# Double-buffered first/second-layer direct outputs with a one-chunk-late reduction, and re-placed rounded slots

A Trainium2 kernel in raw Bass, reviewed for correctness before it was run.

## The reference

~~~python
import numpy as np
import jax
import jax.numpy as jnp
def _softmax(x, axis=-1):
    return jax.nn.softmax(x, axis=axis)
def _gelu(x):
    return jax.nn.gelu(x, approximate=True)
def _silu(x):
    return jax.nn.silu(x)
def _sigmoid(x):
    return jax.nn.sigmoid(x)
def _layernorm(x, axis=-1, eps=1e-05):
    m = jnp.mean(x, axis=axis, keepdims=True)
    v = jnp.var(x, axis=axis, keepdims=True)
    return (x - m) / jnp.sqrt(v + eps)
def _scatter_add(tgt, idx, src, axis=0):
    return tgt.at[idx].add(src)
def _segment_sum(src, seg, n):
    return jax.ops.segment_sum(src, seg, n)
kernel_name = 'mk_dlrm_tower_d1_rec_r8_8b07ad'
def setup_inputs(seed: int=0):
    np.random.seed(seed)
    _w = jnp.asarray
    def _rec_inputs():
        import jax
        import jax.numpy as jnp
        _tk = jax.random.key(seed)
        dense_ctx = jax.random.normal(jax.random.fold_in(_tk, 190), (2048, 16), jnp.float32)
        ids = jnp.stack([jax.random.randint(jax.random.fold_in(_tk, 200 + f), (2048,), 0, v, jnp.int32) for f, v in enumerate([12500, 1250, 125000, 1000, 125000, 12500, 12500, 1250, 1250, 1000, 1000, 1000, 1000, 1250, 1250, 1000, 125000, 12500, 1250, 1250, 12500, 125000, 125000, 1000, 1250, 1000, 1000, 1000, 1000, 12500, 12500, 1000, 1000, 12500, 125000, 125000, 1250, 1000, 125000])], axis=1)
        tbl_0 = 0.05 * jax.random.normal(jax.random.fold_in(_tk, 500 + 0), (12500, 16), jnp.float32)
        tbl_1 = 0.05 * jax.random.normal(jax.random.fold_in(_tk, 500 + 1), (1250, 16), jnp.float32)
        tbl_2 = 0.05 * jax.random.normal(jax.random.fold_in(_tk, 500 + 2), (125000, 16), jnp.float32)
        tbl_3 = 0.05 * jax.random.normal(jax.random.fold_in(_tk, 500 + 3), (1000, 16), jnp.float32)
        tbl_4 = 0.05 * jax.random.normal(jax.random.fold_in(_tk, 500 + 4), (125000, 16), jnp.float32)
        tbl_5 = 0.05 * jax.random.normal(jax.random.fold_in(_tk, 500 + 5), (12500, 16), jnp.float32)
        tbl_6 = 0.05 * jax.random.normal(jax.random.fold_in(_tk, 500 + 6), (12500, 16), jnp.float32)
        tbl_7 = 0.05 * jax.random.normal(jax.random.fold_in(_tk, 500 + 7), (1250, 16), jnp.float32)
        tbl_8 = 0.05 * jax.random.normal(jax.random.fold_in(_tk, 500 + 8), (1250, 16), jnp.float32)
        tbl_9 = 0.05 * jax.random.normal(jax.random.fold_in(_tk, 500 + 9), (1000, 16), jnp.float32)
        tbl_10 = 0.05 * jax.random.normal(jax.random.fold_in(_tk, 500 + 10), (1000, 16), jnp.float32)
        tbl_11 = 0.05 * jax.random.normal(jax.random.fold_in(_tk, 500 + 11), (1000, 16), jnp.float32)
        tbl_12 = 0.05 * jax.random.normal(jax.random.fold_in(_tk, 500 + 12), (1000, 16), jnp.float32)
        tbl_13 = 0.05 * jax.random.normal(jax.random.fold_in(_tk, 500 + 13), (1250, 16), jnp.float32)
        tbl_14 = 0.05 * jax.random.normal(jax.random.fold_in(_tk, 500 + 14), (1250, 16), jnp.float32)
        tbl_15 = 0.05 * jax.random.normal(jax.random.fold_in(_tk, 500 + 15), (1000, 16), jnp.float32)
        tbl_16 = 0.05 * jax.random.normal(jax.random.fold_in(_tk, 500 + 16), (125000, 16), jnp.float32)
        tbl_17 = 0.05 * jax.random.normal(jax.random.fold_in(_tk, 500 + 17), (12500, 16), jnp.float32)
        tbl_18 = 0.05 * jax.random.normal(jax.random.fold_in(_tk, 500 + 18), (1250, 16), jnp.float32)
        tbl_19 = 0.05 * jax.random.normal(jax.random.fold_in(_tk, 500 + 19), (1250, 16), jnp.float32)
        tbl_20 = 0.05 * jax.random.normal(jax.random.fold_in(_tk, 500 + 20), (12500, 16), jnp.float32)
        tbl_21 = 0.05 * jax.random.normal(jax.random.fold_in(_tk, 500 + 21), (125000, 16), jnp.float32)
        tbl_22 = 0.05 * jax.random.normal(jax.random.fold_in(_tk, 500 + 22), (125000, 16), jnp.float32)
        tbl_23 = 0.05 * jax.random.normal(jax.random.fold_in(_tk, 500 + 23), (1000, 16), jnp.float32)
        tbl_24 = 0.05 * jax.random.normal(jax.random.fold_in(_tk, 500 + 24), (1250, 16), jnp.float32)
        tbl_25 = 0.05 * jax.random.normal(jax.random.fold_in(_tk, 500 + 25), (1000, 16), jnp.float32)
        tbl_26 = 0.05 * jax.random.normal(jax.random.fold_in(_tk, 500 + 26), (1000, 16), jnp.float32)
        tbl_27 = 0.05 * jax.random.normal(jax.random.fold_in(_tk, 500 + 27), (1000, 16), jnp.float32)
        tbl_28 = 0.05 * jax.random.normal(jax.random.fold_in(_tk, 500 + 28), (1000, 16), jnp.float32)
        tbl_29 = 0.05 * jax.random.normal(jax.random.fold_in(_tk, 500 + 29), (12500, 16), jnp.float32)
        tbl_30 = 0.05 * jax.random.normal(jax.random.fold_in(_tk, 500 + 30), (12500, 16), jnp.float32)
        tbl_31 = 0.05 * jax.random.normal(jax.random.fold_in(_tk, 500 + 31), (1000, 16), jnp.float32)
        tbl_32 = 0.05 * jax.random.normal(jax.random.fold_in(_tk, 500 + 32), (1000, 16), jnp.float32)
        tbl_33 = 0.05 * jax.random.normal(jax.random.fold_in(_tk, 500 + 33), (12500, 16), jnp.float32)
        tbl_34 = 0.05 * jax.random.normal(jax.random.fold_in(_tk, 500 + 34), (125000, 16), jnp.float32)
        tbl_35 = 0.05 * jax.random.normal(jax.random.fold_in(_tk, 500 + 35), (125000, 16), jnp.float32)
        tbl_36 = 0.05 * jax.random.normal(jax.random.fold_in(_tk, 500 + 36), (1250, 16), jnp.float32)
        tbl_37 = 0.05 * jax.random.normal(jax.random.fold_in(_tk, 500 + 37), (1000, 16), jnp.float32)
        tbl_38 = 0.05 * jax.random.normal(jax.random.fold_in(_tk, 500 + 38), (125000, 16), jnp.float32)
        _rk = jax.random.fold_in(_tk, 7)
        W_top1 = 0.0606339 * jax.random.normal(jax.random.fold_in(_tk, 801), (272, 512), jnp.float32)
        W_top2 = 0.0441942 * jax.random.normal(jax.random.fold_in(_tk, 802), (512, 256), jnp.float32)
        W_top3 = 0.0625 * jax.random.normal(jax.random.fold_in(_tk, 803), (256, 1), jnp.float32)
        b_top1 = jnp.zeros((512,), jnp.float32)
        b_top2 = jnp.zeros((256,), jnp.float32)
        return (dense_ctx, ids, tbl_0, tbl_1, tbl_2, tbl_3, tbl_4, tbl_5, tbl_6, tbl_7, tbl_8, tbl_9, tbl_10, tbl_11, tbl_12, tbl_13, tbl_14, tbl_15, tbl_16, tbl_17, tbl_18, tbl_19, tbl_20, tbl_21, tbl_22, tbl_23, tbl_24, tbl_25, tbl_26, tbl_27, tbl_28, tbl_29, tbl_30, tbl_31, tbl_32, tbl_33, tbl_34, tbl_35, tbl_36, tbl_37, tbl_38, W_top1, b_top1, W_top2, b_top2, W_top3)
    dense_ctx, ids, tbl_0, tbl_1, tbl_2, tbl_3, tbl_4, tbl_5, tbl_6, tbl_7, tbl_8, tbl_9, tbl_10, tbl_11, tbl_12, tbl_13, tbl_14, tbl_15, tbl_16, tbl_17, tbl_18, tbl_19, tbl_20, tbl_21, tbl_22, tbl_23, tbl_24, tbl_25, tbl_26, tbl_27, tbl_28, tbl_29, tbl_30, tbl_31, tbl_32, tbl_33, tbl_34, tbl_35, tbl_36, tbl_37, tbl_38, W_top1, b_top1, W_top2, b_top2, W_top3 = _rec_inputs()
    def _L0_rec_setup():
        import jax, jax.numpy as jnp
        import numpy as np
        B, F0, D = (256, 39, 16)
        LAYER_SIZES = [128, 128, 128]
        key = jax.random.key(seed)
        ks = jax.random.split(key, 1 + 2 * len(LAYER_SIZES))
        inputs = jax.random.normal(ks[0], (B, F0, D), dtype=jnp.float32)
        out = {'inputs': inputs}
        field_nums = [F0]
        for i, size in enumerate(LAYER_SIZES):
            fk = field_nums[-1]
            fan_in = F0 * fk
            scale = np.sqrt(2.0 / (fan_in + size)).astype(np.float32)
            out[f'w{i}'] = jax.random.normal(ks[1 + 2 * i], (F0, fk, size), dtype=jnp.float32) * scale
            out[f'b{i}'] = jnp.zeros((size,), dtype=jnp.float32)
            field_nums.append(size // 2)
        return out
    _L0_rec_all = _L0_rec_setup()
    _L0_rec_in = {k: v for k, v in _L0_rec_all.items() if k in ('w0', 'w1', 'w2', 'b0', 'b1', 'b2')}
    del _L0_rec_all
    return {'dense_ctx': dense_ctx, 'ids': ids, 'tbl_0': tbl_0, 'tbl_1': tbl_1, 'tbl_2': tbl_2, 'tbl_3': tbl_3, 'tbl_4': tbl_4, 'tbl_5': tbl_5, 'tbl_6': tbl_6, 'tbl_7': tbl_7, 'tbl_8': tbl_8, 'tbl_9': tbl_9, 'tbl_10': tbl_10, 'tbl_11': tbl_11, 'tbl_12': tbl_12, 'tbl_13': tbl_13, 'tbl_14': tbl_14, 'tbl_15': tbl_15, 'tbl_16': tbl_16, 'tbl_17': tbl_17, 'tbl_18': tbl_18, 'tbl_19': tbl_19, 'tbl_20': tbl_20, 'tbl_21': tbl_21, 'tbl_22': tbl_22, 'tbl_23': tbl_23, 'tbl_24': tbl_24, 'tbl_25': tbl_25, 'tbl_26': tbl_26, 'tbl_27': tbl_27, 'tbl_28': tbl_28, 'tbl_29': tbl_29, 'tbl_30': tbl_30, 'tbl_31': tbl_31, 'tbl_32': tbl_32, 'tbl_33': tbl_33, 'tbl_34': tbl_34, 'tbl_35': tbl_35, 'tbl_36': tbl_36, 'tbl_37': tbl_37, 'tbl_38': tbl_38, 'W_top1': W_top1, 'b_top1': b_top1, 'W_top2': W_top2, 'b_top2': b_top2, 'W_top3': W_top3, 'L0_rec_w0': _L0_rec_in['w0'], 'L0_rec_w1': _L0_rec_in['w1'], 'L0_rec_w2': _L0_rec_in['w2'], 'L0_rec_b0': _L0_rec_in['b0'], 'L0_rec_b1': _L0_rec_in['b1'], 'L0_rec_b2': _L0_rec_in['b2']}
def reference(dense_ctx, ids, tbl_0, tbl_1, tbl_2, tbl_3, tbl_4, tbl_5, tbl_6, tbl_7, tbl_8, tbl_9, tbl_10, tbl_11, tbl_12, tbl_13, tbl_14, tbl_15, tbl_16, tbl_17, tbl_18, tbl_19, tbl_20, tbl_21, tbl_22, tbl_23, tbl_24, tbl_25, tbl_26, tbl_27, tbl_28, tbl_29, tbl_30, tbl_31, tbl_32, tbl_33, tbl_34, tbl_35, tbl_36, tbl_37, tbl_38, W_top1, b_top1, W_top2, b_top2, W_top3, L0_rec_w0, L0_rec_w1, L0_rec_w2, L0_rec_b0, L0_rec_b1, L0_rec_b2):
    import jax
    import jax.numpy as jnp
    def _L0_rec_ref(inputs, w0, w1, w2, b0, b1, b2):
        import jax, jax.numpy as jnp
        import numpy as np
        B, F0, D = (256, 39, 16)
        LAYER_SIZES = [128, 128, 128]
        x0 = inputs
        xk = inputs
        params = [(w0, b0), (w1, b1), (w2, b2)]
        n_layers = len(params)
        direct = []
        for idx, (W, b) in enumerate(params):
            z = jnp.einsum('bhd,bkd,hks->bsd', x0, xk, W) + b[None, :, None]
            z = jax.nn.relu(z)
            if idx != n_layers - 1:
                half = z.shape[1] // 2
                xk = z[:, :half, :]
                direct.append(z[:, half:, :])
            else:
                direct.append(z)
        logit = jnp.sum(jnp.concatenate(direct, axis=1), axis=-1)
        return logit
    e = jnp.stack([tbl_0[ids[:, 0]], tbl_1[ids[:, 1]], tbl_2[ids[:, 2]], tbl_3[ids[:, 3]], tbl_4[ids[:, 4]], tbl_5[ids[:, 5]], tbl_6[ids[:, 6]], tbl_7[ids[:, 7]], tbl_8[ids[:, 8]], tbl_9[ids[:, 9]], tbl_10[ids[:, 10]], tbl_11[ids[:, 11]], tbl_12[ids[:, 12]], tbl_13[ids[:, 13]], tbl_14[ids[:, 14]], tbl_15[ids[:, 15]], tbl_16[ids[:, 16]], tbl_17[ids[:, 17]], tbl_18[ids[:, 18]], tbl_19[ids[:, 19]], tbl_20[ids[:, 20]], tbl_21[ids[:, 21]], tbl_22[ids[:, 22]], tbl_23[ids[:, 23]], tbl_24[ids[:, 24]], tbl_25[ids[:, 25]], tbl_26[ids[:, 26]], tbl_27[ids[:, 27]], tbl_28[ids[:, 28]], tbl_29[ids[:, 29]], tbl_30[ids[:, 30]], tbl_31[ids[:, 31]], tbl_32[ids[:, 32]], tbl_33[ids[:, 33]], tbl_34[ids[:, 34]], tbl_35[ids[:, 35]], tbl_36[ids[:, 36]], tbl_37[ids[:, 37]], tbl_38[ids[:, 38]]], axis=1)
    z = _L0_rec_ref(e, L0_rec_w0, L0_rec_w1, L0_rec_w2, L0_rec_b0, L0_rec_b1, L0_rec_b2)
    z = z.reshape(z.shape[0], -1)
    h = jnp.concatenate([z, dense_ctx], axis=1)
    h = jnp.maximum(h @ W_top1 + b_top1, 0.0)
    h = jnp.maximum(h @ W_top2 + b_top2, 0.0)
    y = h @ W_top3
    return y
_drawn_inputs = setup_inputs
def setup_inputs(seed=0):
    import zlib
    import numpy as np
    out = dict(_drawn_inputs(seed))
    spreads = {'b_top1': (0.0, 2.0),
     'b_top2': (0.0, 2.0),
     'L0_rec_b0': (0.0, 0.343),
     'L0_rec_b1': (0.0, 0.524),
     'L0_rec_b2': (0.0, 0.8)}
    factors = {'tbl_0': 8.0,
     'tbl_1': 8.0,
     'tbl_2': 8.0,
     'tbl_3': 8.0,
     'tbl_4': 8.0,
     'tbl_5': 8.0,
     'tbl_6': 8.0,
     'tbl_7': 8.0,
     'tbl_8': 8.0,
     'tbl_9': 8.0,
     'tbl_10': 8.0,
     'tbl_11': 8.0,
     'tbl_12': 8.0,
     'tbl_13': 8.0,
     'tbl_14': 8.0,
     'tbl_15': 8.0,
     'tbl_16': 8.0,
     'tbl_17': 8.0,
     'tbl_18': 8.0,
     'tbl_19': 8.0,
     'tbl_20': 8.0,
     'tbl_21': 8.0,
     'tbl_22': 8.0,
     'tbl_23': 8.0,
     'tbl_24': 8.0,
     'tbl_25': 8.0,
     'tbl_26': 8.0,
     'tbl_27': 8.0,
     'tbl_28': 8.0,
     'tbl_29': 8.0,
     'tbl_30': 8.0,
     'tbl_31': 8.0,
     'tbl_32': 8.0,
     'tbl_33': 8.0,
     'tbl_34': 8.0,
     'tbl_35': 8.0,
     'tbl_36': 8.0,
     'tbl_37': 8.0,
     'tbl_38': 8.0,
     'L0_rec_w0': 8.0,
     'L0_rec_w1': 6.252,
     'L0_rec_w2': 4.773,
     'dense_ctx': 8.0}
    for name, (base, spread) in spreads.items():
        noise = np.random.default_rng([zlib.crc32(name.encode()), seed]).standard_normal(out[name].shape)
        drawn = base * np.exp(spread * noise) if base else spread * noise
        out[name] = jnp.asarray(drawn.astype(out[name].dtype))
    for name, factor in factors.items():
        out[name] = (out[name] * factor).astype(out[name].dtype)
    return out
~~~

## The kernel before

This version passed the check below.

~~~python
import concourse.bass as bass
from concourse import mybir
from contextlib import ExitStack
F32 = mybir.dt.float32
I32 = mybir.dt.int32
F32R = mybir.dt.float32r
ALU = mybir.AluOpType
ACT = mybir.ActivationFunctionType
AXIS = mybir.AxisListType
B, F, D, P = 2048, 39, 16, 128
S = 128
HALF = S // 2
GROUPS = B // P
CHUNKS = 4
CB = P // CHUNKS
N = CB * D
DIAG = 3
T0 = 7
R0 = DIAG * F
R0_LAST = 2 * F
TX = 20
WRAP = 20
RING = 6
SL0, SLX = (T0 + 1) // 2, TX // 2
SLC = SL0 + 2 * SLX
COLS = B * D
HALF_SLOT = 2
SPLIT_SLOTS = (1, 4, 7)
SPLIT_RING = 2
assert all(b - a >= RING for a, b in zip(SPLIT_SLOTS, SPLIT_SLOTS[SPLIT_RING:]))
SLOT_TILES = [(2 * k, 2 * k + 1) for k in range(SLX - 1)]
SLOT_TILES.insert(HALF_SLOT, (TX - 2, TX - 1))
SPLIT_TILES = [t for k in SPLIT_SLOTS for t in SLOT_TILES[k]]
PLAIN_TILES = [t for t in range(TX - 1) if t not in SPLIT_TILES]
SPLITS = len(SPLIT_TILES) + 1
ROUNDED_SLOTS = sorted((HALF_SLOT,) + SPLIT_SLOTS)
ROUNDED = len(ROUNDED_SLOTS)
EARLY = sum(k < RING for k in ROUNDED_SLOTS)
SUB_LAG = 2
X0_DIAG_DMAS, X0_PAIRS_DMAS, ST_DMAS = 2 * DIAG, 3, 4
RAW_DMAS, WEIGHT_DMAS, TOP_DMAS = 4, 8, 6
H1, H2, DENSE = 512, 256, 16
NB = 512
def top_order():
    steps = []
    for n in range(B // NB + 1):
        if n < B // NB:
            steps += [("h1", n, m) for m in range(H1 // P)]
        if n > 0:
            steps += [("h2", n - 1, m) for m in range(H2 // P)] + [("y", n - 1, 0)]
    return steps
TOP_ORDER = top_order()
TOP_STEPS = len(TOP_ORDER)
def last_h1(n):
    return TOP_ORDER.index(("h1", n, H1 // P - 1)) + 1
def build(nc, tables, ids, dense_t, w0f, w0s, w1, w2, b0, b1, b2, wt1, bt1, wt2, bt2, wt3, out):
    xt = nc.dram_tensor("x0_transposed", [F + WRAP, COLS], F32, kind="Internal").ap()
    ctx = ExitStack()
    with ctx:
        def sb(name, shape, dt=F32):
            return ctx.enter_context(nc.sbuf_tensor(name, shape, dt))
        def ps(name):
            return ctx.enter_context(nc.psum_tensor(name, [P, N], F32))
        def sem(name):
            return ctx.enter_context(nc.semaphore(name))
        x0_pairs = [sb(f"x0_pairs{i}", [P, TX, N]) for i in range(2)]
        x0_diag = sb("x0_diag", [P, T0 + 1, N])
        prod = sb("prod", [P, RING, 2, N])
        prod_hi = sb("prod_hi", [P, SPLIT_RING, 2, N], F32R)
        prod_lo = sb("prod_lo", [P, SPLIT_RING, 2, N], F32R)
        half_parts = sb("half_parts", [P, N], F32R)
        xk1 = sb("xk1", [P, N])
        xk2 = sb("xk2", [P, N])
        direct01 = sb("direct01", [P, N])
        direct2 = sb("direct2", [P, N])
        logit01 = sb("logit01", [P, B])
        logit2 = sb("logit2", [P, CB + B])
        idx = sb("idx", [P, F], I32)
        emb = sb("emb", [P, F * D])
        stage = sb("stage", [P, CHUNKS, D // 2, CB])
        ident = sb("ident", [P, P])
        w0_sb = sb("w0_sb", [P, T0, S])
        w_plain = [sb(f"w{n}_plain", [P, len(PLAIN_TILES), S]) for n in (1, 2)]
        w_hi = [sb(f"w{n}_hi", [P, SPLITS, S], F32R) for n in (1, 2)]
        w_lo = [sb(f"w{n}_lo", [P, SPLITS, S], F32R) for n in (1, 2)]
        wt3_sb = sb("wt3_sb", [P, H2 // P])
        b0_sb = sb("b0_sb", [P, 1])
        b1_sb = sb("b1_sb", [P, 1])
        b2_sb = sb("b2_sb", [P, 1])
        bt1_sb = sb("bt1_sb", [P, H1 // P])
        bt2_sb = sb("bt2_sb", [P, H2 // P])
        w0_swapped = x0_pairs[1][0:R0, 0:2, :].rearrange("p a n -> p (a n)")[:, 0:T0 * S]
        w_raw = [x0_pairs[1][:, 2 + 2 * i:4 + 2 * i, :].rearrange("p a n -> p (a n)")[:, 0:SPLITS * S]
                 for i in range(2)]
        def top_part(first, n):
            return x0_pairs[0][:, first:first + n, :].rearrange("p a n -> p (a n)")
        wt1a_sb, wt1b_sb, wt1c_sb = top_part(0, 1), top_part(1, 1), top_part(2, 1)[0:DENSE]
        wt2_sb = top_part(3, 2).rearrange("p (t n) -> p t n", n=H2)
        dense_sb = top_part(5, 4)[0:DENSE]
        h2_sb = top_part(9, 4).rearrange("p (i m n) -> p i m n", i=2, n=NB)
        y_sb = top_part(13, 4)[0:1]
        h1_sb = x0_diag[:].rearrange("p (i m) n -> p i m n", i=2)
        z = [ps("z0"), ps("z1"), ps("z2")]
        turned = [ps("turned0"), ps("turned1")]
        top = z + [ps("top0"), ps("top1"), ps("top2")]
        swapped_in = sem("swapped_in")
        raw_in = sem("raw_in")
        w0_summed = sem("w0_summed")
        w_hi_ready = sem("w_hi_ready")
        w_split = sem("w_split")
        weights_in = sem("weights_in")
        top_weights_in = sem("top_weights_in")
        ident_zero = sem("ident_zero")
        ident_ready = sem("ident_ready")
        idx_in = sem("idx_in")
        gather_started = sem("gather_started")
        gathered = sem("gathered")
        turned_ready = sem("turned_ready")
        stage_ready = sem("stage_ready")
        xt_stored = sem("xt_stored")
        x0_diag_in = sem("x0_diag_in")
        x0_pairs_in = [sem(f"x0_pairs_in{i}") for i in range(2)]
        prod_ready = sem("prod_ready")
        hi_ready = sem("hi_ready")
        lo_ready = sem("lo_ready")
        slot_free = sem("slot_free")
        xk_ready = [sem("xk1_ready"), sem("xk2_ready")]
        direct01_ready = sem("direct01_ready")
        direct2_ready = sem("direct2_ready")
        summed01 = sem("summed01")
        summed2 = sem("summed2")
        h_ready = sem("h_ready")
        h_relu = sem("h_relu")
        y_stored = sem("y_stored")
        block = ctx.enter_context(nc.Block())
        @block.sync
        def _(sp):
            sp.dma_start(w0_swapped, w0s).then_inc(swapped_in, 16)
            sp.dma_start(w0_sb[0:R0].rearrange("p t s -> p (t s)"), w0f).then_inc(swapped_in, 16)
            plain = len(PLAIN_TILES)
            for n, w in enumerate((w1, w2)):
                raw = w_raw[n].rearrange("p (t s) -> p t s", s=S)
                sp.dma_start(raw[:, 0:SPLITS - 1], w[:, plain:plain + SPLITS - 1]).then_inc(raw_in, 16)
                sp.dma_start(raw[:, SPLITS - 1], w[:, TX - 1]).then_inc(raw_in, 16)
            loads = [(w_plain[0][:], w1[:, 0:plain]), (w_plain[1][:], w2[:, 0:plain]),
                     (b0_sb[:], b0), (b1_sb[:], b1), (b2_sb[:], b2),
                     (bt1_sb[:], bt1), (bt2_sb[:], bt2), (wt3_sb[:], wt3)]
            assert len(loads) == WEIGHT_DMAS
            for dst, src in loads:
                sp.dma_start(dst, src).then_inc(weights_in, 16)
            slots_done = sp.alloc_register("slots_done")
            def ahead(value):
                return value if isinstance(value, int) else sp.snap(value)
            def store_group(bt):
                first = ahead(bt * (P * D))
                sp.wait_ge(stage_ready, 2 * (bt + 1))
                cols = xt[:, bass.ds(first, P * D)].rearrange(
                    "f (c e n) -> f c e n", c=CHUNKS, e=2)
                for half in range(2):
                    src = stage[half:2 * F:2].rearrange("p c d b -> p c (d b)")
                    sp.dma_start(cols[0:F, :, half, :], src).then_inc(xt_stored, 16)
                    sp.dma_start(cols[F:F + WRAP, :, half, :], src[0:WRAP]).then_inc(xt_stored, 16)
            def load_chunk(bt, c):
                first = ahead(bt * (P * D) + c * N)
                slots = (bt * CHUNKS + c) * SLC - SLC + SL0 + 1
                if not isinstance(bt, int):
                    sp.reg_mov(slots_done, slots)
                    slots = slots_done
                if c == 0:
                    sp.wait_ge(xt_stored, 16 * ST_DMAS * (bt + 1))
                if not (isinstance(bt, int) and bt == c == 0):
                    sp.wait_ge(prod_ready, slots)
                chunk = xt[:, bass.ds(first, N)]
                for i in range(DIAG):
                    rows = slice(i * F, (i + 1) * F)
                    shifted = bass.AP(tensor=chunk.tensor, offset=chunk[i:i + F].offset,
                                      ap=[[COLS, F], [DIAG * COLS, T0], [1, N]])
                    sp.dma_start(x0_diag[rows, 0:T0, :], shifted).then_inc(x0_diag_in, 16)
                    sp.dma_start(x0_diag[rows, T0, :], chunk[0:F]).then_inc(x0_diag_in, 16)
                buf, loaded = x0_pairs[c % 2], x0_pairs_in[c % 2]
                for half in range(2):
                    src = chunk[half:half + F - 1].rearrange("(t two) n -> t two n", two=2)[:, 0, :]
                    sp.dma_start(buf[half * HALF:(half + 1) * HALF, 0:TX - 1, :],
                                 src.partition_broadcast(HALF)).then_inc(loaded, 16)
                src = chunk[F - 1:F].rearrange("o n -> (o n)")
                sp.dma_start(buf[:, TX - 1, :], src.partition_broadcast(P)).then_inc(loaded, 16)
            def load_top():
                sp.wait_ge(prod_ready, (GROUPS * CHUNKS - 1) * SLC + SL0 + 1)
                loads = [
                    (wt1a_sb[0:HALF], wt1[HALF:P]), (wt1a_sb[HALF:P], wt1[0:HALF]),
                    (wt1b_sb, wt1[P:2 * P]), (wt1c_sb, wt1[2 * P:2 * P + DENSE]),
                    (wt2_sb, wt2.rearrange("(t p) n -> p t n", p=P)), (dense_sb, dense_t),
                ]
                assert len(loads) == TOP_DMAS
                for dst, src in loads:
                    sp.dma_start(dst, src).then_inc(top_weights_in, 16)
            store_group(0)
            sp.wait_ge(w0_summed, 1)
            sp.wait_ge(w_split, 2)
            load_chunk(0, 0)
            def group(bt, last):
                for c in range(CHUNKS):
                    if c == 2 and not last:
                        store_group(bt + 1)
                    if c < CHUNKS - 1:
                        load_chunk(bt, c + 1)
                    elif not last:
                        load_chunk(bt + 1, 0)
                    else:
                        load_top()
            with sp.Fori(0, GROUPS - 1) as bt:
                group(bt, False)
            group(GROUPS - 1, True)
            sp.wait_ge(h_relu, TOP_STEPS)
            sp.dma_start(out, y_sb).then_inc(y_stored, 16)
            sp.wait_ge(y_stored, 16)
        @block.gpsimd
        def _(pool):
            nc.gpsimd.memset(ident[:], 0.0).then_inc(ident_zero, 1)
            pool.wait_ge(ident_zero, 1)
            nc.gpsimd.affine_select(out=ident[:], in_=ident[:], compare_op=ALU.not_equal, fill=1.0,
                                    base=0, pattern=[[-1, P]], channel_multiplier=1
                                    ).then_inc(ident_ready, 1)
            def gather(bt, first):
                if not first:
                    pool.wait_ge(gathered, 16 * F * bt)
                    pool.sem_inc(gather_started, 1)
                pool.dma_start(idx[:], ids[bass.ds(bt * P, P), :]).then_inc(idx_in, 16)
                pool.wait_ge(idx_in, 16 * (bt + 1))
                if not first:
                    pool.wait_ge(turned_ready, 2 * bt)
                pool.sem_inc(gather_started, 1)
                for f in range(F):
                    nc.gpsimd.indirect_dma_start(
                        out=emb[:, f * D:(f + 1) * D], out_offset=None, in_=tables[f],
                        in_offset=bass.IndirectOffsetOnAxis(ap=idx[:, f:f + 1], axis=0),
                    ).then_inc(gathered, 16)
            gather(0, True)
            with pool.Fori(1, GROUPS) as bt:
                gather(bt, False)
        @block.vector
        def _(dve):
            nc.vector.memset(z[2][:], 0.0).then_inc(summed2, 1)
            dve.sem_inc(slot_free, RING)
            dve.wait_ge(swapped_in, 32)
            w0 = w0_sb[0:R0].rearrange("p t s -> p (t s)")
            nc.vector.tensor_tensor(w0, w0, w0_swapped, ALU.add).then_inc(w0_summed, 1)
            for n in range(2):
                dve.wait_ge(w_hi_ready, n + 1)
                nc.vector.tensor_tensor(w_lo[n][:].rearrange("p t s -> p (t s)"), w_raw[n],
                                        w_hi[n][:].bitcast(F32).rearrange("p t s -> p (t s)"),
                                        ALU.subtract).then_inc(w_split, 1)
            def product(slot, pos, a, xk):
                rows, n = a.shape[0], a.shape[1]
                dve.wait_ge(slot_free, slot + 1)
                nc.vector.tensor_tensor(prod[0:rows, pos % RING, 0:n, :], a,
                                        xk.unsqueeze(1).broadcast_to([rows, n, N]),
                                        ALU.mult).then_inc(prod_ready, 1)
            def layer0(slot, pos, chunk):
                dve.wait_ge(x0_diag_in, 16 * X0_DIAG_DMAS * (chunk + 1))
                for k in range(SL0):
                    n = min(2, T0 - 2 * k)
                    product(slot + k, pos + k, x0_diag[0:R0, 2 * k:2 * k + n, :],
                            x0_diag[0:R0, T0, :])
            def low_parts(k, pos, split, layer, chunk):
                dve.wait_ge(hi_ready, (chunk * 2 + layer - 1) * ROUNDED + ROUNDED_SLOTS.index(k) + 1)
                held = prod[:, pos % RING]
                if k == HALF_SLOT:
                    nc.vector.tensor_tensor(half_parts[HALF:P], held[HALF:P, 1, :],
                                            half_parts[HALF:P].bitcast(F32),
                                            ALU.subtract).then_inc(lo_ready, 1)
                else:
                    nc.vector.tensor_tensor(prod_lo[:, split % SPLIT_RING], held,
                                            prod_hi[:, split % SPLIT_RING].bitcast(F32),
                                            ALU.subtract).then_inc(lo_ready, 1)
            def layer(n, slot, pos, split, copies, xk, chunk, sums_at, sums):
                for k in range(SLX + SUB_LAG):
                    if k < SLX:
                        t = SLOT_TILES[k][0]
                        product(slot + k, pos + k, copies[:, t:t + 2, :], xk[:])
                    if k - SUB_LAG in ROUNDED_SLOTS:
                        low_parts(k - SUB_LAG, pos + k - SUB_LAG, split, n, chunk)
                        split += k - SUB_LAG in SPLIT_SLOTS
                    if k == sums_at:
                        sums()
                return split
            def sum01(chunk):
                dve.wait_ge(direct01_ready, 2 * chunk + 2)
                nc.vector.tensor_reduce(logit01[:, bass.ds(chunk * CB, CB)],
                                        direct01[:].rearrange("p (d b) -> p b d", b=CB),
                                        AXIS.X, ALU.add).then_inc(summed01, 1)
            def sum2(chunk):
                dve.wait_ge(direct2_ready, chunk + 1)
                nc.vector.tensor_reduce(logit2[:, bass.ds(chunk * CB, CB)],
                                        direct2[:].rearrange("p (d b) -> p b d", b=CB),
                                        AXIS.X, ALU.add).then_inc(summed2, 1)
            layer0(0, 0, 0)
            def group(bt, last):
                split = 0
                for c in range(CHUNKS):
                    chunk = bt * CHUNKS + c
                    slot, pos = SL0 + chunk * SLC, SL0 + c * SLC
                    copies = x0_pairs[c % 2]
                    dve.wait_ge(x0_pairs_in[c % 2],
                                16 * X0_PAIRS_DMAS * (bt * (CHUNKS // 2) + c // 2 + 1))
                    dve.wait_ge(xk_ready[0], chunk + 1)
                    split = layer(1, slot, pos, split, copies, xk1, chunk, 8, lambda: sum2(chunk))
                    slot, pos = slot + SLX, pos + SLX
                    if not (last and c == CHUNKS - 1):
                        layer0(slot, pos, chunk + 1)
                        slot, pos = slot + SL0, pos + SL0
                    dve.wait_ge(xk_ready[1], chunk + 1)
                    split = layer(2, slot, pos, split, copies, xk2, chunk, 3, lambda: sum01(chunk))
            with dve.Fori(0, GROUPS - 1) as bt:
                group(bt, False)
            group(GROUPS - 1, True)
            sum2(GROUPS * CHUNKS)
        @block.scalar
        def _(act):
            def fill_stage(bt):
                if not (isinstance(bt, int) and bt == 0):
                    act.wait_ge(xt_stored, 16 * ST_DMAS * bt)
                for q in range(2):
                    act.wait_ge(turned_ready, 2 * bt + q + 1)
                    nc.scalar.copy(stage[0:2 * F, :, 4 * q:4 * q + 4, :].rearrange("p c d b -> p d c b"),
                                   turned[q][0:2 * F].rearrange("p (d c b) -> p d c b", d=4, c=CHUNKS)
                                   ).then_inc(stage_ready, 1)
            def round_slots(slots, slot, pos, split):
                for k in slots:
                    act.wait_ge(prod_ready, slot + k + 1)
                    held = prod[:, (pos + k) % RING]
                    if k == HALF_SLOT:
                        nc.scalar.copy(half_parts[:], held[:, 1, :]).then_inc(hi_ready, 1)
                    else:
                        nc.scalar.copy(prod_hi[:, split % SPLIT_RING], held).then_inc(hi_ready, 1)
                        split += 1
                return split
            def hand_on(layer, xk, b, slots):
                act.wait_ge(slot_free, RING + slots)
                nc.scalar.activation(xk[0:HALF], z[layer][0:HALF], ACT.Relu, bias=b[0:HALF])
                nc.scalar.activation(xk[HALF:P], z[layer][0:HALF], ACT.Relu, bias=b[0:HALF]
                                     ).then_inc(xk_ready[layer], 1)
            def direct_0():
                nc.scalar.activation(direct01[HALF:P], z[0][HALF:P], ACT.Relu, bias=b0_sb[HALF:P]
                                     ).then_inc(direct01_ready, 1)
            def direct_2(chunk, slots):
                act.wait_ge(slot_free, RING + slots)
                act.wait_ge(summed2, chunk + 1)
                nc.scalar.activation(direct2[:], z[2][:], ACT.Relu, bias=b2_sb[:]
                                     ).then_inc(direct2_ready, 1)
            act.wait_ge(raw_in, 16 * RAW_DMAS)
            for n in range(2):
                nc.scalar.copy(w_hi[n][:].rearrange("p t s -> p (t s)"), w_raw[n]
                               ).then_inc(w_hi_ready, 1)
            act.wait_ge(weights_in, 16 * WEIGHT_DMAS)
            fill_stage(0)
            hand_on(0, xk1, b0_sb, SL0)
            direct_0()
            def group(bt, last):
                split = 0
                for c in range(CHUNKS):
                    chunk = bt * CHUNKS + c
                    slot, pos = SL0 + chunk * SLC, SL0 + c * SLC
                    split = round_slots(ROUNDED_SLOTS[:EARLY], slot, pos, split)
                    direct_2(chunk, slot)
                    split = round_slots(ROUNDED_SLOTS[EARLY:], slot, pos, split)
                    slot, pos = slot + SLX, pos + SLX
                    hand_on(1, xk2, b1_sb, slot)
                    nc.scalar.activation(direct01[0:HALF], z[1][HALF:P], ACT.Relu, bias=b1_sb[HALF:P]
                                         ).then_inc(direct01_ready, 1)
                    if c == 1 and not last:
                        fill_stage(bt + 1)
                    if last and c == CHUNKS - 1:
                        split = round_slots(ROUNDED_SLOTS, slot, pos, split)
                    else:
                        slot, pos = slot + SL0, pos + SL0
                        split = round_slots(ROUNDED_SLOTS[:EARLY], slot, pos, split)
                        hand_on(0, xk1, b0_sb, slot)
                        act.wait_ge(summed01, chunk + 1)
                        direct_0()
                        split = round_slots(ROUNDED_SLOTS[EARLY:], slot, pos, split)
            with act.Fori(0, GROUPS - 1) as bt:
                group(bt, False)
            group(GROUPS - 1, True)
            direct_2(GROUPS * CHUNKS, SLC * CHUNKS * GROUPS)
            for step, (kind, n, m) in enumerate(TOP_ORDER):
                act.wait_ge(h_ready, step + 1)
                acc = top[step % len(top)]
                if kind == "h1":
                    nc.scalar.activation(h1_sb[:, n % 2, m, :], acc[:], ACT.Relu,
                                         bias=bt1_sb[:, m:m + 1]).then_inc(h_relu, 1)
                elif kind == "h2":
                    nc.scalar.activation(h2_sb[:, n % 2, m, :], acc[:], ACT.Relu,
                                         bias=bt2_sb[:, m:m + 1]).then_inc(h_relu, 1)
                else:
                    nc.scalar.copy(y_sb[:, n * NB:(n + 1) * NB], acc[0:1, :]).then_inc(h_relu, 1)
        @block.tensor
        def _(pe):
            def transpose_group(bt):
                pe.wait_ge(gathered, 16 * F * (bt + 1))
                if not (isinstance(bt, int) and bt == 0):
                    pe.wait_ge(stage_ready, 2 * bt)
                for d in range(D // 2):
                    ins = nc.tensor.transpose(turned[d // 4][0:2 * F, d % 4 * P:(d % 4 + 1) * P],
                                              emb[:, d:F * D:D // 2], ident[:])
                    if d % 4 == 3:
                        ins.then_inc(turned_ready, 1)
            def layer0(slot, pos):
                for k in range(SL0):
                    pe.wait_ge(prod_ready, slot + k + 1)
                    for t in range(2 * k, min(2 * k + 2, T0)):
                        rows = R0_LAST if t == T0 - 1 else R0
                        ins = nc.tensor.matmul(z[0][:], w0_sb[0:rows, t, :],
                                               prod[0:rows, (pos + k) % RING, t % 2, :],
                                               start=(t == 0), stop=(t == T0 - 1))
                    ins.then_inc(slot_free, 1)
            def layer(n, slot, pos, split, chunk):
                whole, hi, lo = w_plain[n - 1], w_hi[n - 1], w_lo[n - 1]
                for k in range(SLX):
                    held = prod[:, (pos + k) % RING]
                    if k in ROUNDED_SLOTS:
                        pe.wait_ge(lo_ready, (chunk * 2 + n - 1) * ROUNDED + ROUNDED_SLOTS.index(k) + 1)
                    else:
                        pe.wait_ge(prod_ready, slot + k + 1)
                    terms = []
                    for place, t in enumerate(SLOT_TILES[k]):
                        if t == TX - 1:
                            i = SPLITS - 1
                            terms += [(lo[:, i, :], half_parts[:]), (hi[:, i, :], half_parts[:])]
                        elif t in SPLIT_TILES:
                            i = SPLIT_TILES.index(t)
                            p_hi = prod_hi[:, split % SPLIT_RING, place, :]
                            p_lo = prod_lo[:, split % SPLIT_RING, place, :]
                            terms += [(lo[:, i, :], p_hi), (hi[:, i, :], p_lo), (hi[:, i, :], p_hi)]
                        else:
                            terms.append((whole[:, PLAIN_TILES.index(t), :], held[:, place, :]))
                    for i, (w, x) in enumerate(terms):
                        ins = nc.tensor.matmul(z[n][:], w, x, start=(k == i == 0),
                                               stop=(k == SLX - 1 and i == len(terms) - 1))
                    ins.then_inc(slot_free, 1)
                    split += k in SPLIT_SLOTS
                return split
            pe.wait_ge(ident_ready, 1)
            transpose_group(0)
            pe.wait_ge(w0_summed, 1)
            pe.wait_ge(w_split, 2)
            pe.wait_ge(weights_in, 16 * WEIGHT_DMAS)
            layer0(0, 0)
            def group(bt, last):
                split = 0
                for c in range(CHUNKS):
                    chunk = bt * CHUNKS + c
                    slot, pos = SL0 + chunk * SLC, SL0 + c * SLC
                    pe.wait_ge(direct01_ready, 2 * chunk + 1)
                    split = layer(1, slot, pos, split, chunk)
                    slot, pos = slot + SLX, pos + SLX
                    if c == 1 and not last:
                        transpose_group(bt + 1)
                    if not (last and c == CHUNKS - 1):
                        layer0(slot, pos)
                        slot, pos = slot + SL0, pos + SL0
                    pe.wait_ge(direct2_ready, chunk + 1)
                    split = layer(2, slot, pos, split, chunk)
            with pe.Fori(0, GROUPS - 1) as bt:
                group(bt, False)
            group(GROUPS - 1, True)
            pe.wait_ge(top_weights_in, 16 * TOP_DMAS)
            pe.wait_ge(summed01, GROUPS * CHUNKS)
            pe.wait_ge(summed2, GROUPS * CHUNKS + 2)
            pe.wait_ge(direct2_ready, GROUPS * CHUNKS + 1)
            for step, (kind, n, m) in enumerate(TOP_ORDER):
                acc = top[step % len(top)]
                if step >= len(top):
                    pe.wait_ge(h_relu, step - len(top) + 1)
                cols, rows = slice(n * NB, (n + 1) * NB), slice(m * P, (m + 1) * P)
                if kind == "h1":
                    terms = [(wt1a_sb[:, rows], logit01[:, cols]),
                             (wt1b_sb[:, rows], logit2[:, CB + n * NB:CB + (n + 1) * NB]),
                             (wt1c_sb[:, rows], dense_sb[:, cols])]
                elif kind == "h2":
                    pe.wait_ge(h_relu, last_h1(n))
                    terms = [(wt2_sb[:, k, rows], h1_sb[:, n % 2, k, :]) for k in range(H1 // P)]
                else:
                    pe.wait_ge(h_relu, step)
                    terms = [(wt3_sb[:, k:k + 1], h2_sb[:, n % 2, k, :]) for k in range(H2 // P)]
                for k, (w, x) in enumerate(terms):
                    ins = nc.tensor.matmul(acc[0:w.shape[1]], w, x, start=(k == 0),
                                           stop=(k == len(terms) - 1))
                ins.then_inc(h_ready, 1)
def kernel(**inputs):
    import numpy as np
    import concourse.bacc as bacc
    from concourse.bass_utils import run_bass_kernel_spmd
    raw = {k: np.asarray(v) for k, v in inputs.items()}
    h = np.arange(F)
    w0 = raw["L0_rec_w0"]
    w0f = np.zeros((R0, T0, S), w0.dtype)
    w0s = np.zeros((R0, T0, S), w0.dtype)
    for j in range(F // 2 + 1):
        t, rows = j // DIAG, slice(j % DIAG * F, (j % DIAG + 1) * F)
        w0f[rows, t] = w0[h, (h + j) % F]
        if j > 0:
            w0s[rows, t] = w0[(h + j) % F, h]
    def by_tile(w):
        rows = w.reshape(F * HALF, S)
        tiles = [rows[t * P:(t + 1) * P] for t in PLAIN_TILES + SPLIT_TILES]
        tiles.append(np.concatenate([rows[(TX - 1) * P:]] * 2))
        return np.ascontiguousarray(np.stack(tiles, axis=1))
    arrays = {f"in_tbl_{f}": raw[f"tbl_{f}"] for f in range(F)}
    arrays.update(
        in_ids=raw["ids"],
        in_dense_t=np.ascontiguousarray(raw["dense_ctx"].T),
        in_w0f=w0f.reshape(R0, T0 * S),
        in_w0s=w0s.reshape(R0, T0 * S),
        in_w1=by_tile(raw["L0_rec_w1"]),
        in_w2=by_tile(raw["L0_rec_w2"]),
        in_b0=raw["L0_rec_b0"].reshape(S, 1),
        in_b1=raw["L0_rec_b1"].reshape(S, 1),
        in_b2=raw["L0_rec_b2"].reshape(S, 1),
        in_wt1=raw["W_top1"],
        in_bt1=np.ascontiguousarray(raw["b_top1"].reshape(H1 // P, P).T),
        in_wt2=raw["W_top2"],
        in_bt2=np.ascontiguousarray(raw["b_top2"].reshape(H2 // P, P).T),
        in_wt3=np.ascontiguousarray(raw["W_top3"].reshape(H2 // P, P).T),
    )
    nc = bacc.Bacc("TRN2", target_bir_lowering=False, num_devices=1)
    aps = {k: nc.dram_tensor(k, a.shape, mybir.dt.from_np(a.dtype), kind="ExternalInput").ap()
           for k, a in arrays.items()}
    out = nc.dram_tensor("out_y", (1, B), F32, kind="ExternalOutput").ap()
    names = ["ids", "dense_t", "w0f", "w0s", "w1", "w2", "b0", "b1", "b2",
             "wt1", "bt1", "wt2", "bt2", "wt3"]
    build(nc, [aps[f"in_tbl_{f}"] for f in range(F)], *(aps["in_" + k] for k in names), out)
    r = run_bass_kernel_spmd(nc, [arrays], core_ids=[0])
    return r.results[0]["out_y"].reshape(B, 1)
~~~

## The change

The vector engine should no longer wait for fresh direct outputs in the middle of a product stream. `direct01` becomes two buffers, and each chunk reduces the previous chunk's buffer into a `logit01` shifted by `CB` columns, as `logit2` already does. Both reductions move between layer 0 and layer 2. The split and half slots move to 2, 5, 8 and 6 so that rounding on the scalar engine has more lead.

~~~diff
--- before.py
+++ after.py
@@ -23,10 +23,10 @@
 RING = 6
 SL0, SLX = (T0 + 1) // 2, TX // 2
 SLC = SL0 + 2 * SLX
 COLS = B * D
-HALF_SLOT = 2
-SPLIT_SLOTS = (1, 4, 7)
+HALF_SLOT = 6
+SPLIT_SLOTS = (2,5,8)
 SPLIT_RING = 2
 assert all(b - a >= RING for a, b in zip(SPLIT_SLOTS, SPLIT_SLOTS[SPLIT_RING:]))
 SLOT_TILES = [(2 * k, 2 * k + 1) for k in range(SLX - 1)]
 SLOT_TILES.insert(HALF_SLOT, (TX - 2, TX - 1))
@@ -70,11 +70,11 @@
         prod_lo = sb("prod_lo", [P, SPLIT_RING, 2, N], F32R)
         half_parts = sb("half_parts", [P, N], F32R)
         xk1 = sb("xk1", [P, N])
         xk2 = sb("xk2", [P, N])
-        direct01 = sb("direct01", [P, N])
+        direct01 = [sb(f"direct01_{i}", [P, N]) for i in range(2)]
         direct2 = sb("direct2", [P, N])
-        logit01 = sb("logit01", [P, B])
+        logit01 = sb("logit01", [P, CB + B])
         logit2 = sb("logit2", [P, CB + B])
         idx = sb("idx", [P, F], I32)
         emb = sb("emb", [P, F * D])
         stage = sb("stage", [P, CHUNKS, D // 2, CB])
@@ -126,13 +126,15 @@
         slot_free = sem("slot_free")
         xk_ready = [sem("xk1_ready"), sem("xk2_ready")]
         direct01_ready = sem("direct01_ready")
         direct2_ready = sem("direct2_ready")
+        direct01_cleared = sem("direct01_cleared")
         summed01 = sem("summed01")
         summed2 = sem("summed2")
         h_ready = sem("h_ready")
         h_relu = sem("h_relu")
         y_stored = sem("y_stored")
+        print("left", nc.sbuf_bytes_remaining)
         block = ctx.enter_context(nc.Block())
         @block.sync
         def _(sp):
             sp.dma_start(w0_swapped, w0s).then_inc(swapped_in, 16)
@@ -239,8 +241,9 @@
             with pool.Fori(1, GROUPS) as bt:
                 gather(bt, False)
         @block.vector
         def _(dve):
+            nc.vector.memset(direct01[1][:], 0.0).then_inc(direct01_cleared, 1)
             nc.vector.memset(z[2][:], 0.0).then_inc(summed2, 1)
             dve.sem_inc(slot_free, RING)
             dve.wait_ge(swapped_in, 32)
             w0 = w0_sb[0:R0].rearrange("p t s -> p (t s)")
@@ -272,29 +275,27 @@
                 else:
                     nc.vector.tensor_tensor(prod_lo[:, split % SPLIT_RING], held,
                                             prod_hi[:, split % SPLIT_RING].bitcast(F32),
                                             ALU.subtract).then_inc(lo_ready, 1)
-            def layer(n, slot, pos, split, copies, xk, chunk, sums_at, sums):
+            def layer(n, slot, pos, split, copies, xk, chunk):
                 for k in range(SLX + SUB_LAG):
                     if k < SLX:
                         t = SLOT_TILES[k][0]
                         product(slot + k, pos + k, copies[:, t:t + 2, :], xk[:])
                     if k - SUB_LAG in ROUNDED_SLOTS:
                         low_parts(k - SUB_LAG, pos + k - SUB_LAG, split, n, chunk)
                         split += k - SUB_LAG in SPLIT_SLOTS
-                    if k == sums_at:
-                        sums()
                 return split
-            def sum01(chunk):
-                dve.wait_ge(direct01_ready, 2 * chunk + 2)
+            def sum01(chunk, c):
                 nc.vector.tensor_reduce(logit01[:, bass.ds(chunk * CB, CB)],
-                                        direct01[:].rearrange("p (d b) -> p b d", b=CB),
+                                        direct01[(c - 1) % 2][:].rearrange("p (d b) -> p b d", b=CB),
                                         AXIS.X, ALU.add).then_inc(summed01, 1)
             def sum2(chunk):
                 dve.wait_ge(direct2_ready, chunk + 1)
                 nc.vector.tensor_reduce(logit2[:, bass.ds(chunk * CB, CB)],
                                         direct2[:].rearrange("p (d b) -> p b d", b=CB),
                                         AXIS.X, ALU.add).then_inc(summed2, 1)
+            dve.wait_ge(direct01_cleared, 1)
             layer0(0, 0, 0)
             def group(bt, last):
                 split = 0
                 for c in range(CHUNKS):
@@ -303,18 +304,23 @@
                     copies = x0_pairs[c % 2]
                     dve.wait_ge(x0_pairs_in[c % 2],
                                 16 * X0_PAIRS_DMAS * (bt * (CHUNKS // 2) + c // 2 + 1))
                     dve.wait_ge(xk_ready[0], chunk + 1)
-                    split = layer(1, slot, pos, split, copies, xk1, chunk, 8, lambda: sum2(chunk))
+                    split = layer(1, slot, pos, split, copies, xk1, chunk)
                     slot, pos = slot + SLX, pos + SLX
                     if not (last and c == CHUNKS - 1):
                         layer0(slot, pos, chunk + 1)
                         slot, pos = slot + SL0, pos + SL0
+                    sum2(chunk)
+                    dve.wait_ge(direct01_ready, 2 * chunk + 1)
+                    sum01(chunk, c)
                     dve.wait_ge(xk_ready[1], chunk + 1)
-                    split = layer(2, slot, pos, split, copies, xk2, chunk, 3, lambda: sum01(chunk))
+                    split = layer(2, slot, pos, split, copies, xk2, chunk)
             with dve.Fori(0, GROUPS - 1) as bt:
                 group(bt, False)
             group(GROUPS - 1, True)
+            dve.wait_ge(direct01_ready, 2 * GROUPS * CHUNKS)
+            sum01(GROUPS * CHUNKS, 0)
             sum2(GROUPS * CHUNKS)
         @block.scalar
         def _(act):
             def fill_stage(bt):
@@ -339,10 +345,10 @@
                 act.wait_ge(slot_free, RING + slots)
                 nc.scalar.activation(xk[0:HALF], z[layer][0:HALF], ACT.Relu, bias=b[0:HALF])
                 nc.scalar.activation(xk[HALF:P], z[layer][0:HALF], ACT.Relu, bias=b[0:HALF]
                                      ).then_inc(xk_ready[layer], 1)
-            def direct_0():
-                nc.scalar.activation(direct01[HALF:P], z[0][HALF:P], ACT.Relu, bias=b0_sb[HALF:P]
+            def direct_0(c):
+                nc.scalar.activation(direct01[c % 2][HALF:P], z[0][HALF:P], ACT.Relu, bias=b0_sb[HALF:P]
                                      ).then_inc(direct01_ready, 1)
             def direct_2(chunk, slots):
                 act.wait_ge(slot_free, RING + slots)
                 act.wait_ge(summed2, chunk + 1)
@@ -354,9 +360,9 @@
                                ).then_inc(w_hi_ready, 1)
             act.wait_ge(weights_in, 16 * WEIGHT_DMAS)
             fill_stage(0)
             hand_on(0, xk1, b0_sb, SL0)
-            direct_0()
+            direct_0(0)
             def group(bt, last):
                 split = 0
                 for c in range(CHUNKS):
                     chunk = bt * CHUNKS + c
@@ -365,9 +371,9 @@
                     direct_2(chunk, slot)
                     split = round_slots(ROUNDED_SLOTS[EARLY:], slot, pos, split)
                     slot, pos = slot + SLX, pos + SLX
                     hand_on(1, xk2, b1_sb, slot)
-                    nc.scalar.activation(direct01[0:HALF], z[1][HALF:P], ACT.Relu, bias=b1_sb[HALF:P]
+                    nc.scalar.activation(direct01[c % 2][0:HALF], z[1][HALF:P], ACT.Relu, bias=b1_sb[HALF:P]
                                          ).then_inc(direct01_ready, 1)
                     if c == 1 and not last:
                         fill_stage(bt + 1)
                     if last and c == CHUNKS - 1:
@@ -376,9 +382,9 @@
                         slot, pos = slot + SL0, pos + SL0
                         split = round_slots(ROUNDED_SLOTS[:EARLY], slot, pos, split)
                         hand_on(0, xk1, b0_sb, slot)
                         act.wait_ge(summed01, chunk + 1)
-                        direct_0()
+                        direct_0(c + 1)
                         split = round_slots(ROUNDED_SLOTS[EARLY:], slot, pos, split)
             with act.Fori(0, GROUPS - 1) as bt:
                 group(bt, False)
             group(GROUPS - 1, True)
@@ -464,18 +470,18 @@
             with pe.Fori(0, GROUPS - 1) as bt:
                 group(bt, False)
             group(GROUPS - 1, True)
             pe.wait_ge(top_weights_in, 16 * TOP_DMAS)
-            pe.wait_ge(summed01, GROUPS * CHUNKS)
+            pe.wait_ge(summed01, GROUPS * CHUNKS + 1)
             pe.wait_ge(summed2, GROUPS * CHUNKS + 2)
             pe.wait_ge(direct2_ready, GROUPS * CHUNKS + 1)
             for step, (kind, n, m) in enumerate(TOP_ORDER):
                 acc = top[step % len(top)]
                 if step >= len(top):
                     pe.wait_ge(h_relu, step - len(top) + 1)
                 cols, rows = slice(n * NB, (n + 1) * NB), slice(m * P, (m + 1) * P)
                 if kind == "h1":
-                    terms = [(wt1a_sb[:, rows], logit01[:, cols]),
+                    terms = [(wt1a_sb[:, rows], logit01[:, CB + n * NB:CB + (n + 1) * NB]),
                              (wt1b_sb[:, rows], logit2[:, CB + n * NB:CB + (n + 1) * NB]),
                              (wt1c_sb[:, rows], dense_sb[:, cols])]
                 elif kind == "h2":
                     pe.wait_ge(h_relu, last_h1(n))
~~~

## The check

The check is the build for the chip, then a run in the instruction-level simulator with its race detector on. The run must end, and the outputs must be finite and agree with the reference within bounds. The ways it can end:

A. it passes
B. a data race: two accesses to the same memory (SBUF, PSUM or DRAM) that nothing orders, a PSUM bank conflict among them
C. a semaphore race: a wait that different increments can meet, or an increment or clear that is not ordered with a wait and can change what the wait sees
D. deadlock or hang: instructions wait on each other for ever, whether the build finds the cycle, the simulator stops, or the run times out
E. NaN or inf turns up in an output or on the way
F. wrong values: finite, but they differ from the reference by more than the check allows
G. a read of memory that was never written or still holds another tile's data, or an access out of bounds
H. the build refuses the kernel: no space, an operand or instruction that the hardware rules do not allow, or a check of the builder such as low-precision accumulation
I. the chip stops the program with an error

## The review, before the run

**`direct01`, the riskiest buffer.** The scalar engine writes it and the vector engine reduces it.
- `direct01_ready` reaches 2g+1 after `direct_0` of chunk g, and 2g+2 after the z[1] half of chunk g.
- `sum01(chunk, c)` reads `direct01[(c - 1) % 2]`, which holds chunk-1. That buffer is complete at count 2·chunk. The wait is `2 * chunk + 1`, so it suffices.
- `CHUNKS` is 4, so the parity of `c` equals the parity of `chunk` across loop trips.
- Reuse: `direct_0(c + 1)` overwrites the buffer that `sum01(chunk)` read, and it waits for `summed01` at chunk+1, which is exactly that reduction.
- The z[1] half of a chunk follows its own `direct_0` in scalar program order, so it inherits the guard.

**First and last trips.**
- `sum01(0, 0)` reads `direct01[1]`, zeroed by the new memset. `dve.wait_ge(direct01_cleared, 1)` orders the two on the same engine.
- The first scalar write to that buffer is `direct_0(1)`, which waits for `summed01` at 1.
- The final `sum01(GROUPS * CHUNKS, 0)` waits for 128 = 64 + 64 increments. It reads buffer 1, which holds chunk 63, and writes columns 2048 to 2079 of the 2080.
- The top layer reads columns 32 to 2079, all written by calls 1 to 64.
- There are 65 `sum01` calls, which matches `GROUPS * CHUNKS + 1`.

**`direct2`.** `summed2` is 1 from the memset plus 65 calls, or 66, matching the tensor engine's wait. `direct_2(chunk)` needs chunk+1, which `sum2(chunk-1)` supplied before the previous layer 2. The later position of `sum2` therefore closes no cycle.

**Cycle search.**
- The vector engine stops at `sum01(chunk)` for `direct_0(chunk)`, which the scalar engine issues in the previous chunk. That `direct_0` waits for `sum01(chunk-1)`, which is already past.
- Early rounding now covers slots 2 and 5. Product 5 needs every slot before its layer consumed. Ahead of layer 2 that includes layer 0, whose matmuls need nothing from the scalar engine. Ahead of layer 1 it is the previous layer 2, whose rounding is already issued.
- The low part of slot 2 is issued at k=4, before product 8 needs slot 2 consumed. The low parts of 5, 6 and 8 come at k=7, 8 and 10, inside `range(SLX + SUB_LAG)`.

**`prod_hi` and `prod_lo`, ring of two.** Over layer 1, layer 0, layer 2 and the next layer 1, the split slots fall at 2, 5, 8, 16, 19, 22, 26, 29, 32. Alternate ones differ by at least 6, so the `slot_free` wait behind the product covers reuse. In the last chunk, without layer 0, they are 2, 5, 8, 12, 15, 18, with gaps 6, 7, 7, 6. Each group has 24 splits, so restarting `split` at 0 keeps parity. `half_parts` recurs 10 or 14 slots apart.

**Order of rounded slots.** All engines use the sorted list [2, 5, 6, 8], so `hi_ready` and `lo_ready` indices agree.

**Tiles and weights.** `SLOT_TILES[6]` is (18, 19). The split tiles are 4, 5, 10, 11, 14 and 15, and 13 tiles are plain. `by_tile`, the loads and the matmul lookups derive from the same lists, and all sizes are unchanged. Slots 0 and 9 are still plain, and the start and stop flags are sound. The split arithmetic keeps the same terms.

**PSUM.** z[0] and z[1] remain guarded by the tensor engine's wait for `direct01_ready` at 2·chunk+1. At the top stage, z[1] is covered because the last `sum01` waited for 128.

**Space.** The old tensors take about 204,550 bytes per partition. The change adds 2,048 + 128, giving about 206,730. The Trainium skill's "SBUF — State Buffer" page puts the usable amount near 208 KiB, or 212,992 bytes, so about 6 KB should remain.

**Least trusted place.** `print("left", nc.sbuf_bytes_remaining)` relies on an attribute the rest of the kernel never uses. If it is absent, the build stops there. It has no effect on the program otherwise.

Chances: A 88%, B 3%, C 1%, D 2%, E 0.5%, F 1%, G 0.5%, H 3.5%, I 0.5%.

Forecast: A

## The result

The version passed the check.

## An earlier try

An earlier version of this change deadlocked:

~~~text
DeadlockException: Deadlock detected!
simulate(): machine quiescent with 19 timeline(s) still parked — deadlock:
  core 0 I-1516: parked on SemWait { wait: SyncWait { sync_type: semaphore, id: 124, ant_name: Some("direct01_ready"), wait_mode: sem_ge_imm, wait_value: Some(129), wait_reg: None }, receive_overhead_ns: 7 }
  core 0 I-1518: parked on DeviceAcquire { device: Engine { engine: DVE, component: WAIT_STAGE }, role: OTHER, parts: DeviceParts { mask: 65535, mode: 0 } }
  core 0 I-1868: parked on SemWait { wait: SyncWait { sync_type: semaphore, id: 129, ant_name: Some("h_ready"), wait_mode: sem_ge_imm, wait_value: Some(1), wait_reg: None }, receive_overhead_ns: 8 }
  core 0 I-1870: parked on DeviceAcquire { device: Engine { engine: Activation, component: WAIT_STAGE }, role: OTHER, parts: DeviceParts { mask: 65535, mode: 0 } }
  core 0 I-1872: parked on DeviceAcquire { device: Engine { engine: Activation, component: WAIT_STAGE }, role: OTHER, parts: DeviceParts { mask: 65535, mode: 0 } }
  core 0 I-1874: parked on DeviceAcquire { device: Engine { engine: Activation, component: WAIT_STAGE }, role: OTHER, parts: DeviceParts { mask: 65535, mode: 0 } }
[cut]
~~~

From that version to this one:

~~~diff
--- before.py
+++ after.py
@@ -286,15 +286,15 @@
                         split += k - SUB_LAG in SPLIT_SLOTS
                 return split
             def sum01(chunk, c):
-                dve.wait_ge(direct01_ready, 2 * chunk + 1)
                 nc.vector.tensor_reduce(logit01[:, bass.ds(chunk * CB, CB)],
-                                        direct01[(c + 1) % 2][:].rearrange("p (d b) -> p b d", b=CB),
+                                        direct01[(c - 1) % 2][:].rearrange("p (d b) -> p b d", b=CB),
                                         AXIS.X, ALU.add).then_inc(summed01, 1)
             def sum2(chunk):
                 dve.wait_ge(direct2_ready, chunk + 1)
                 nc.vector.tensor_reduce(logit2[:, bass.ds(chunk * CB, CB)],
                                         direct2[:].rearrange("p (d b) -> p b d", b=CB),
                                         AXIS.X, ALU.add).then_inc(summed2, 1)
+            dve.wait_ge(direct01_cleared, 1)
             layer0(0, 0, 0)
             def group(bt, last):
                 split = 0
@@ -311,12 +311,14 @@
                         layer0(slot, pos, chunk + 1)
                         slot, pos = slot + SL0, pos + SL0
                     sum2(chunk)
+                    dve.wait_ge(direct01_ready, 2 * chunk + 1)
                     sum01(chunk, c)
                     dve.wait_ge(xk_ready[1], chunk + 1)
                     split = layer(2, slot, pos, split, copies, xk2, chunk)
             with dve.Fori(0, GROUPS - 1) as bt:
                 group(bt, False)
             group(GROUPS - 1, True)
+            dve.wait_ge(direct01_ready, 2 * GROUPS * CHUNKS)
             sum01(GROUPS * CHUNKS, 0)
             sum2(GROUPS * CHUNKS)
         @block.scalar
~~~

## Why

**Outcome.** The version passed. The earlier try shows which number had to be right.

**The drain wait after the loop.** In the earlier try, `sum01` itself held `dve.wait_ge(direct01_ready, 2 * chunk + 1)`. The call after the last group is `sum01(GROUPS * CHUNKS, 0)`, and there the wait asks for 129.

Only the scalar engine raises `direct01_ready`. `direct_0` runs 64 times: once in the prologue and once in every chunk except the last, where the branch `if last and c == CHUNKS - 1` skips it. The z[1] half runs 64 times. The ceiling is 128.

In code order the scalar engine's last increment is the z[1] half of chunk 63. It comes before the `direct_2(GROUPS * CHUNKS, ...)` call and the top loop. The vector engine's wait for 129 stands after `group(GROUPS - 1, True)`. No instruction left in the program could raise the count, so this is a missing increment, not an order cycle.

The rest follows. The tensor engine needs `summed01` at 65, which only that reduction would supply. The scalar engine therefore parks at `h_ready` 1. The tool text shows both the 129 and the `h_ready` wait.

This version moves the wait to the callers. The loop keeps `2 * chunk + 1`, and the drain uses `dve.wait_ge(direct01_ready, 2 * GROUPS * CHUNKS)`, which is 128. One less, 127, is reached once `direct_0` of chunk 63 is done. That wait would no longer cover the z[1] half, and the order would rest on layer 2's `hi_ready` waits, whose increments come later in the scalar engine's program (not run).

**Why the loop wait is met.** `sum01(chunk, c)` reads chunk-1's data, complete at 2·chunk. The wait asks for one more, `direct_0` of the current chunk. The prologue or the previous chunk always issues that one. In the previous chunk it stands behind waits for layer-2 products 2 and 5, for layer 0's `slot_free` count and for `sum01(chunk - 1)`. The vector engine has already issued those products and that call.

**Buffer choice and reuse.** The edit from `(c + 1) % 2` to `(c - 1) % 2` changes nothing, because both have the same parity. Group boundaries are safe because `CHUNKS` is 4. `direct_0(c + 1)` overwrites the buffer that `sum01(chunk, c)` read, and `act.wait_ge(summed01, chunk + 1)` waits for exactly that call. Waiting for `chunk` would drop that direct guard, and the order would rest on the early rounding's `prod_ready` waits, whose layer-2 products follow `sum01(chunk, c)` on the vector engine (not run).

**First trip.** `sum01(0, 0)` reads `direct01[1]` before any scalar write. The memset fills it, and `dve.wait_ge(direct01_cleared, 1)` orders the two. Without the memset the read would meet unwritten memory (not run). The result lands in columns 0 to 31 of `logit01`, which the top layer skips by starting at `CB`.

**End of the kernel.** `pe.wait_ge(summed01, GROUPS * CHUNKS + 1)` counts all 65 calls. It also covers reuse of z[1] by the top layer, because the last call came after count 128.

**Moved slots.** The split slots are 2, 5, 8, and alternate ones are at least 6 apart, the depth of `RING`. The product behind each reuse of `prod_hi` therefore waits for the older slot's consumption. Slot 8's low part falls at k=10, inside `range(SLX + SUB_LAG)`.

**Not settled.** The earlier try also lacked the `direct01_cleared` wait, and its printed output shows only the deadlock. Whether the race detector objects to that lack is not shown. The value printed by `print("left", ...)` is not shown, nor is any gain in time.

## On a chip

The new orderings rest on explicit semaphores in the code, including the one between the memset and its same-engine read; the Trainium skill's "VectorE: DVE Perf Modes" page says program order alone does not make such a read safe. No chip run is shown, so the precision of the float32r split products on silicon, and any speed gained by moving the reductions, stay open.

## The review in hindsight

The forecast of A was right. The deciding step was counting increments against the drain: "The final `sum01(GROUPS * CHUNKS, 0)` waits for 128 = 64 + 64 increments." The earlier try failed at that same place by asking for 129, so the review checked the number that mattered.

The review also took the first trip, the parity across groups and the guard on `direct_0(c + 1)` from their lines, and all three hold. Its cycle search followed the scalar engine's early rounding as well as the reductions.

Its least trusted place, the `print` line, proved harmless. The fit in space was argued by adding up tensor sizes, and the pass agrees with it. No real flaw stands out.

## What to carry to other kernels

When a reduction is moved one trip late, the extra call after the loop needs its own wait value if the loop's wait would ask there for an increment that the last trip skips. Count every increment in the program, leaving out those the last trip skips, and check that the drain asks for no more than that total and no less than the buffer it reads needs; here 129 against 128 hung the simulated machine. Check the first trip as well: the buffer it reads must be filled, and the fill ordered with the read by a wait or an explicit drain even on one engine.
